# A change to a kernel

A Trainium2 kernel in raw Bass. Each change is traced through the code before it is run; then its result is given, and at the end why.

## The inputs

The reference program's inputs, by name, type and shape:

~~~text
L0_attn_x: float32 [8, 512, 128]
L0_attn_w_in: float32 [128, 128]
L0_attn_log_lambda: float32 [128]
L0_attn_w_out: float32 [128, 128]
L0_attn_D_skip: float32 [128]
L0_attn_ln1_g: float32 [128]
L0_attn_ln1_b: float32 [128]
L0_attn_ln2_g: float32 [128]
L0_attn_ln2_b: float32 [128]
L0_attn_w1: float32 [256, 128]
L0_attn_b1: float32 [256]
L0_attn_w2: float32 [128, 256]
L0_attn_b2: float32 [128]
L0_ffn_router_w: float32 [8, 128]
L0_ffn_w1: float32 [8, 256, 128]
L0_ffn_w2: float32 [8, 128, 256]
L1_attn_Wq: float32 [128, 128]
L1_attn_Wk: float32 [128, 128]
L1_attn_Wv: float32 [128, 128]
L1_attn_Wo: float32 [128, 128]
L1_ffn_gate_w: float32 [128, 8]
L1_ffn_bias: float32 [8]
L1_ffn_up_w: float32 [8, 128, 512]
L1_ffn_up_b: float32 [8, 512]
L1_ffn_down_w: float32 [8, 512, 128]
L1_ffn_down_b: float32 [8, 128]
L1_ffn_sw_up: float32 [128, 512]
L1_ffn_sb_up: float32 [512]
L1_ffn_sw_down: float32 [512, 128]
L1_ffn_sb_down: float32 [128]
~~~

## The kernel

This version passes the check below. Parts that the changes do not touch are left out, as marked.

~~~python
import concourse.bass as bass
from concourse import mybir
from contextlib import ExitStack
F32 = mybir.dt.float32
F32R = mybir.dt.float32r
BF16 = mybir.dt.bfloat16
I32 = mybir.dt.int32
ALU = mybir.AluOpType
ACT = mybir.ActivationFunctionType
AX = mybir.AxisListType
P = 128
B, T = 8, 512
TB = T // P
NT = B * TB
E = 8
F0 = 2
F1 = 4
H, DH = 16, 8
HG = 4
# ... lines 20 to 24 left out
SLOTS = sum(GS)
BODIES = SLOTS // (2 * TB)
RINGB = 4
G = H // HG
SLAB = P // HG
EPS = 1e-5
ZR = 8
NEG = -1e30
BIG = 3e38
LOW = -50.0
VEC = ['L0_attn_log_lambda', 'L0_attn_D_skip', 'L0_attn_ln1_g', 'L0_attn_ln1_b', 'L0_attn_ln2_g',
# ... lines 36 to 41 stand in the diff
    eng.wait_ge(sem, count)
    if not isinstance(count, int):
        eng.sem_inc(wait_apart.pace[eng.engine])
def setup(nc, s, A, sem, sb):
    nat = sb("nat", [P, 10, P])
    vrow = sb("vrow", [NVEC, P])
    uprow = sb("uprow", [E * F1, P])
    rtrow = sb("rtrow", [E, P])
    brow = sb("brow", [1, 2 * P + E])
    sel = sb("sel", [1, 3, P])
    one = sb("one", [1, P])
    stats = sb("stats", [P, NT, 6])
# ... lines 54 to 91 stand in the diff
            pool.memset(s.ident[:, :], 0.0).then_inc(cst, 1)
            pool.memset(s.identb[:, :], 0.0).then_inc(cst, 1)
            pool.memset(s.later[:, :], 0.0).then_inc(cst, 1)
            pool.memset(s.laterT[:, :], 0.0).then_inc(cst, 1)
            pool.memset(s.before[:, :], 1.0).then_inc(cst, 1)
            pool.memset(s.zero[:, :], 0.0).then_inc(cst, 1)
            pool.memset(s.keep[:, :], 1.0).then_inc(cst, 1)
            pool.wait_ge(cst, 7)
            pool.affine_select(out=s.before[:, :], in_=s.before[:, :], compare_op=ALU.is_gt, fill=0.0, base=0,
                               pattern=[[1, P]], channel_multiplier=-1).then_inc(cst, 1)
            for g in range(NG):
                pool.memset(s.keep[:, E * TB * FIRST[g]:E * TB * (FIRST[g] + GROUPS[g]):TB * GROUPS[g]], 0.0).then_inc(cst, 1)
            pool.memset(s.keep[:, E * NT:E * NT + 1], 0.0).then_inc(cst, 1)
            pool.memset(s.onesb[:, :], 1.0).then_inc(cst, 1)
            pool.iota(s.tileno[:, :], pattern=[[1, max(GS)]], base=0, channel_multiplier=0, allow_small_or_imprecise_dtypes=True).then_inc(cst, 1)
            for m in (s.ident, s.identb):
# ... lines 108 to 114 left out
                pool.memset(s.rev[:, e:e + 1], float(E - e)).then_inc(cst, 1)
            pool.memset(s.eps1[:, :], EPS).then_inc(cst, 1)
            pool.memset(s.eps2[:, :], EPS * EPS).then_inc(cst, 1)
            pool.memset(s.low[:, :], LOW).then_inc(cst, 1)
            pool.memset(one[:, :], 1.0).then_inc(cst, 1)
            pool.memset(sel[:, :, :], 0.0).then_inc(cst, 1)
            pool.wait_ge(cst, CONSTANTS)
            selv = sel[:, :, :].rearrange("p r (g c) -> p r g c", g=HG)
            pool.memset(selv[:, 0, :, DH:2 * DH], -1.0).then_inc(cst2, 1)
            pool.memset(selv[:, 1, :, 2 * DH:3 * DH], -1.0).then_inc(cst2, 1)
            pool.memset(selv[:, 1, :, 3 * DH:3 * DH + 2], 1.0).then_inc(cst2, 1)
# ... lines 126 to 150 stand in the diff
                ins.then_inc(chain, 1)
# ... lines 152 to 176 stand in the diff
            pe.transpose(at(4, 0, NVEC), vrow[:, :], s.ident[0:NVEC, 0:NVEC]).then_inc(turned, 1)
            pe.transpose(at(5, 0, E * F1), uprow[:, :], s.ident[0:E * F1, 0:E * F1]).then_inc(turned, 1)
            pe.transpose(at(6, 0, E), rtrow[:, :], s.ident[0:E, 0:E]).then_inc(turned, 1)
            for a, b in ((0, P), (2 * P, 2 * P + E)):
# ... lines 181 to 193 stand in the diff
    for j in range(TB):
        m = dve.bn_stats(s.st[:, j, :], s.X[:, bass.ds(TB * b + j, 1), :])
    m.then_inc(st_ready, 1)
    wait_apart(dve, st_ready, b + (B * k + 1))
    if isinstance(b, int):
        for j in range(TB):
            m = dve.bn_aggr(s.mv[:, TB * b + j, :], s.st[:, j, :])
        m.then_inc(mv_ready, 2)
        return
    for j in range(TB):
        m = dve.bn_aggr(s.mvt[:, j, :], s.st[:, j, :])
    m.then_inc(mv_ready, 1)
    dve.wait_ge(mv_ready, 2 * b + (2 * B * k + 1))
    dve.tensor_copy(s.mv[:, bass.ds(TB * b, TB), :], s.mvt[:, :, :]).then_inc(mv_ready, 1)
STDS = (0, 2, 2, 4)
EARLY = TB * 3
def scale_roots(act, s, k):
    st_ready, mv_ready, std_ready, done = s.stats_sems
    tiles = slice(0, EARLY if k == 2 else NT)
    act.wait_ge(mv_ready, 2 * B * k + 2 * (EARLY // TB if k == 2 else B))
    act.activation(s.std[:, tiles], s.mv[:, tiles, 1], ACT.Sqrt, bias=s.eps1[:, :]).then_inc(std_ready, 1)
    if k == 0:
        act.activation(s.std2[:, :], s.mv[:, :, 1], ACT.Sqrt, bias=s.eps2[:, :], scale=1.0 + EPS).then_inc(std_ready, 1)
def scales(dve, s, k):
    st_ready, mv_ready, std_ready, done = s.stats_sems
    tiles = slice(0, EARLY if k == 2 else NT)
    dve.wait_ge(std_ready, STDS[k] + 1)
    dve.reciprocal(s.rstd[:, tiles], s.std[:, tiles]).then_inc(done, 1)
    if k == 0:
        dve.wait_ge(std_ready, 2)
        dve.reciprocal(s.rr[:, :], s.std2[:, :]).then_inc(done, 1)
    dve.wait_ge(done, STDS[k] + 1 + (k == 0))
# ... lines 226 to 236 left out
def top_of(dve, s, link, g, k, layer=0):
# ... lines 238 to 243 left out
    link(dve.tensor_reduce(top, L, AX.X, ALU.max))
    link(dve.tensor_tensor(hot, L, bc(top), ALU.is_equal))
    link(dve.tensor_tensor(hot, hot, rev, ALU.mult))
    link(dve.tensor_reduce(gt, hot, AX.X, ALU.max))
# ... lines 248 to 253 left out
def rank(pe, s, g, ps, layer=0):
# ... lines 255 to 257 left out
    pe.matmul(ps[:, 0:n], s.before[:, :], Mb, start=True, stop=True)
    pe.matmul(ps[:, n:2 * n], s.onesb[:, :], Mb, start=True, stop=True).then_inc(s.rank_ps, 1)
def read_rank(dve, s, g, ps, layer=0):
    dve.wait_ge(s.rank_ps, NG * layer + g + 1)
    n = E * TB * GROUPS[g]
    dve.tensor_copy(s.rk[:, 0:2 * n], ps[:, 0:2 * n]).then_inc(s.rank_read, 1)
def place(dve, s, link, g, layer=0):
# ... lines 265 to 269 left out
    before, inside = s.rk[:, 0:n], s.rk[:, n:2 * n]
# ... lines 271 to 278 left out
    link(dve.tensor_tensor_scan(ends, s.keep[:, E * NT:E * NT + E], tot, 0.0, ALU.mult, ALU.add))
# ... lines 280 to 287 left out
    link(dve.tensor_reduce(s.tef[0:1, slots], cmp, AX.X, ALU.add))
    link(dve.tensor_scalar(s.te[0:1, slots], s.tef[0:1, slots], float(E - 1), None, ALU.min))
    for k in range(2):
        hot, gt = s.hot[:, k, tiles, :], s.gt[:, tiles]
        link(dve.tensor_tensor(hot, hot, pos, ALU.mult))
        link(dve.tensor_reduce(gt, hot, AX.X, ALU.add))
# ... lines 294 to 305 left out
def lru_block(nc, s, A, sem, sb):
    def pair(name, shape):
        return [sb(f"{name}{k}", shape) for k in range(2)]
# ... lines 309 to 313 left out
    zeros, zeros_ready = spare[:, (2 * F0 + 2) * T:(2 * F0 + 2) * T + ZR * P], sem("zeros_ready")
    st2, mv2, sd2 = pair("st2", [P, TB, 6]), pair("mv2", [P, TB, 2]), pair("sd2", [P, TB])
    nm1, nmx = sb("nm1", [P, NT]), sb("nmx", [P, NT])
# ... lines 317 to 320 left out
    q = {n: sem(n + "_l") for n in names}
    bank = lambda k: s.ps[:, 512 * k:512 * k + 512]
    psT, psU, psX, psO = ([bank(2 * n), bank(2 * n + 1)] for n in range(4))
# ... lines 324 to 327 left out
    jobs = []
    for half, W in enumerate((s.w1T[:, :, :].rearrange("p e (c d) -> p (e c) d", c=F0), s.w2T[:, :, :])):
        for c in range(0, E * F0, 4):
            jobs.append(([s.stage[:, E * F0 * half + c + k, :] for k in range(4)],
                         W[:, c:c + 4, :].rearrange("p c d -> p (c d)")))
    job_bank = (psX[B % 2], psT[B % 2])
    with nc.Block() as block:
        @block.sync
        def _(sp):
            sp.wait_ge(zeros_ready, 1)
            for g, x in enumerate(s.xslots):
                sp.dma_start(x.rearrange("(p a n) d -> p a (n d)", a=GS[g] // ZR, n=ZR),
                             zeros.unsqueeze(1).broadcast_to([P, GS[g] // ZR, ZR * P])).then_inc(s.zeroed, 16)
            sp.dma_start(s.stage[:, 0:2 * E, :], A['L0_ffn_w1'].rearrange("e (c p) d -> p (e c) d", p=P)).then_inc(s.w0_in, 16)
            sp.dma_start(s.stage[:, 2 * E:4 * E, :].rearrange("p (e c) f -> p e (c f)", e=E),
                         A['L0_ffn_w2'].rearrange("e p f -> p e f")).then_inc(s.w0_in, 16)
            sp.dma_start(s.up[:, :, :], A['L1_ffn_up_w'].rearrange("e p f -> p e f")).then_inc(s.w1_in, 16)
            sp.dma_start(s.down[:, :, :], A['L1_ffn_down_w'].rearrange("e (c p) d -> p (e c) d", p=P)).then_inc(s.w1_in, 16)
            sp.wait_ge(s.zeroed, 16 * NG)
        @block.vector
        def _(dve):
# ... lines 349 to 359 left out
            def second_stats(b):
                k = b % 2
                dve.wait_ge(q["x1_ready"], b + 1)
                for j in range(TB):
                    w = dve.bn_stats(st2[k][:, j, :], x1[k][:, j, :])
                link(w)
                for j in range(TB):
                    w = dve.bn_aggr(mv2[k][:, j, :], st2[k][:, j, :])
# ... lines 368 to 376 left out
            def finish(b):
                dve.wait_ge(q["xb_ready"], b + 1)
                dve.wait_ge(q["mlp_ready"], b + 1)
                dve.tensor_tensor(s.X[:, tiles(b), :].rearrange("p j d -> p (j d)"), psO[b % 2], flat(xb[b % 2]), ALU.add)\
                   .then_inc(q["x_done"], 1)
            def third_scale(b):
                dve.wait_ge(q["sdx_ready"], b + 1)
                link(dve.reciprocal(s.rstd[:, tiles(b)], s.std[:, tiles(b)]))
                dve.scalar_tensor_tensor(nmx[:, tiles(b)], s.mv[:, tiles(b), 0], -1.0, s.rstd[:, tiles(b)], ALU.mult, ALU.mult)\
# ... lines 386 to 390 left out
            def turned(g):
                dve.wait_ge(q["w_turned"], g + 1)
                dve.tensor_copy(jobs[g][1], job_bank[1]).then_inc(q["w_odd"], 1)
            def turn(t):
# ... lines 395 to 409 left out
                if t == B:
                    turned(1)
                if t == B + 1:
                    turned(7)
                if before:
                    finish(t - 1)
                if t == B:
                    turned(3)
                    turned(5)
                if t + 1 < B:
                    recurrence(t + 1)
                if t == RANK - 1:
                    logits(t - 2)
                    dve.wait_ge(q["logit_read"], t - 1)
                    top_of(dve, s, link, 0, 0)
# ... lines 425 to 431 stand in the diff
                turn(t)
            logits(B - 1)
            s.linked = link.count
        @block.gpsimd
        def _(pool):
            def norm(b):
                if b >= 2:
                    pool.wait_ge(q["x1_ready"], b - 1)
                for j in range(TB):
                    t = TB * b + j
                    w = pool.tensor_scalar(u0[b % 2][:, j, :], s.X[:, t, :], s.mv[:, t, 0:1], s.rstd[:, t:t + 1],
                                           ALU.subtract, ALU.mult)
                w.then_inc(q["u0_ready"], 1)
            def outer(b):
# ... lines 446 to 451 left out
                pool.tensor_tensor(xb[k][:, :, :], xb[k][:, :, :], s.X[:, tiles(b), :], ALU.add).then_inc(q["xb_ready"], 1)
            pool.memset(zeros, 0.0).then_inc(zeros_ready, 1)
            pool.wait_ge(s.stats_sems[3], 2)
# ... lines 455 to 468 left out
        def _(act):
            def first_norm(b):
                for j in range(TB):
                    t = TB * b + j
                    w = act.activation(n1[b % 2][:, j, :], s.X[:, t, :], ACT.Identity, bias=nm1[:, t:t + 1], scale=s.rr[:, t:t + 1])
                w.then_inc(q["n1_ready"], 1)
            def input_(b):
                act.wait_ge(q["u_turned"], b + 1)
                act.activation(u1[b % 2][:, :], psT[b % 2], ACT.Identity, bias=s.vec[:, B1V:B1V + 1],
                               scale=s.vec[:, G1:G1 + 1]).then_inc(q["u1_ready"], 1)
            def turned_in(g):
                act.wait_ge(q["w_turned"], g + 1)
                act.copy(jobs[g][1], job_bank[0]).then_inc(q["w_even"], 1)
            def turn(t):
                here, before, third = t < B, 1 <= t <= B, t >= 2
                if before:
                    k = (t - 1) % 2
                    act.wait_ge(q["h_turned"], t)
                    act.activation(h[k][:, :], psT[k], ACT.Identity, bias=s.vec[:, B2V:B2V + 1],
                                   scale=s.vec[:, G2:G2 + 1]).then_inc(q["h_ready"], 1)
                if third:
                    b = t - 2
                    act.wait_ge(s.stats_sems[1], 2 * B + 2 * b + 2)
                    act.activation(s.std[:, tiles(b)], s.mv[:, tiles(b), 1], ACT.Sqrt, bias=s.eps1[:, :]).then_inc(q["sdx_ready"], 1)
                if before:
                    k = (t - 1) % 2
                    for c, ps in enumerate((psU[k], psX[k])):
                        act.wait_ge(q["hid_ready"], F0 * (t - 1) + c + 1)
                        w = act.activation(hm[k][:, c, :], ps, ACT.Relu, bias=s.vec[:, HB + c:HB + c + 1])
                    w.then_inc(q["hm_ready"], 1)
                if t == B:
                    turned_in(0)
# ... lines 501 to 506 left out
                if t == B + 1:
                    turned_in(6)
                if third:
                    act.wait_ge(q["nmx_ready"], b + 1)
                    for j in range(TB * b, TB * b + TB):
                        w = act.activation(s.XN[:, j, :], s.X[:, j, :], ACT.Identity, bias=nmx[:, j:j + 1], scale=s.rstd[:, j:j + 1])
                    w.then_inc(q["xn_ready"], 1)
                if t == B:
                    turned_in(2)
                if third:
                    act.wait_ge(q["xn_turned"], b + 1)
                    act.activation(s.xs[t % 2][:, :], psU[t % 2], ACT.Identity).then_inc(q["xs_ready"], 1)
                if t == B:
# ... lines 520 to 526 stand in the diff
            first_norm(1)
            for t in range(TURNS):
                turn(t)
        @block.tensor
        def _(pe):
            def turn_rows(source, ps, done):
                for j in range(TB):
                    w = pe.transpose(ps[:, j * P:j * P + P], source[:, j, :], s.ident[:, :])
                w.then_inc(done, 1)
            def weight_rows(g):
                if g >= 2:
                    pe.wait_ge(q["w_odd" if g % 2 else "w_even"], g // 2)
                for k, source in enumerate(jobs[g][0]):
                    w = pe.transpose(job_bank[g % 2][:, k * P:k * P + P], source, s.ident[:, :])
                w.then_inc(q["w_turned"], 1)
            def project(b):
                pe.wait_ge(q["u1_ready"], b + 1)
                pe.matmul(psU[b % 2], s.winT[:, :], u1[b % 2][:, :], start=True, stop=True).then_inc(q["up_ready"], 1)
            def turn(t):
# ... lines 546 to 554 left out
                if before:
# ... lines 556 to 558 left out
                    for c, ps in enumerate((psU[k], psX[k])):
                        pe.matmul(ps, s.m1T[:, P + c * P:2 * P + c * P], h[k][:, :], start=True, stop=True).then_inc(q["hid_ready"], 1)
# ... lines 561 to 611 left out
def normalise(dve, s, nb, mu, r, i, chain, count):
    tiles = bass.ds(TB * i, TB)
    dve.tensor_copy(mu[:, :], s.mv[:, tiles, 0])
    dve.tensor_copy(r[:, :], s.rstd[:, tiles])
    dve.tensor_copy(nb[:, :, :], s.X[:, tiles, :]).then_inc(chain, 1)
# ... lines 617 to 621 left out
def route(nc, s, sem):
    tag = "_route"
    nb_ready, turned, xs_ready, xn_ready, logit_ready, logit_read, xf_done, chain = (
        sem(n + tag) for n in ("nb_ready", "turned", "xs_ready", "xn_ready", "logit_ready", "logit_read", "xf_done", "chain"))
# ... lines 626 to 628 left out
    psT = [s.ps[:, 512 * k:512 * k + 512] for k in two]
    psL = [s.ps[:, 512 * (2 + k):512 * (2 + k) + TB * E].rearrange("p (j e) -> p j e", e=E) for k in two]
    psR = [s.ps[:, 512 * (4 + g):512 * (4 + g) + 512] for g in range(NG)]
    with nc.Block() as block:
        @block.vector
        def _(dve):
            def norm(b, k):
                dve.wait_ge(turned, b + 1)
# ... lines 637 to 642 left out
            scales(dve, s, 3)
# ... lines 644 to 653 left out
            wide = [P, NT, E]
# ... lines 655 to 671 left out
            link(dve.tensor_tensor(s.top[:, :, :], s.top[:, :, :], s.gt[:, :].unsqueeze(1).broadcast_to([P, 2, NT]), ALU.mult))
# ... lines 673 to 679 left out
        def _(act):
            act.sem_inc(xn_ready, 2)
            scale_roots(act, s, 3)
            with act.Fori(0, B // 2) as i:
                for k in two:
# ... lines 685 to 687 left out
                    act.wait_ge(turned, b + 3)
# ... lines 689 to 704 left out
        def _(pe):
            def turn(b, k):
                pe.wait_ge(nb_ready, b + 1)
                for j in range(TB):
                    m = pe.transpose(psT[k][:, j * P:j * P + P], nb[k][:, j, :], s.ident[:, :])
                m.then_inc(turned, 1)
            def logits(b, k):
                pe.wait_ge(xs_ready, b + 1)
                pe.wait_ge(logit_read, b + 1)
                for j in range(TB):
                    m = pe.matmul(psL[k][:, j, :], xs[k][:, j * P:j * P + P], s.gateW[:, :], start=True, stop=True)
                m.then_inc(logit_ready, 1)
            pe.sem_inc(turned, 2)
# ... lines 718 to 728 left out
class Sums:
    def __init__(self, sem, layer):
        self.gathered = [sem(f"gathered{w}_{layer}") for w in range(RINGB)]
        self.combined, self.chain, self.links, self.layer = sem(f"combined_{layer}"), sem(f"chain_sums_{layer}"), 0, layer
# ... lines 733 to 743 left out
def combine(dve, s, sums, b, x_done=None):
# ... lines 745 to 753 left out
    xs = s.X[:, TB * b:TB * b + TB, :]
# ... lines 755 to 757 left out
    if sums.layer == 1:
        link(dve.tensor_tensor(acc, acc, s.SH[:, TB * b:TB * b + TB, :], ALU.add))
        link(dve.tensor_reduce(s.mu[0][:, :], acc, AX.X, ALU.max, apply_absolute_value=True))
# ... lines 761 to 769 left out
def experts(nc, s, sem, layer, out=None):
    tag = "x" + str(layer)
    def sems(name, count):
        return [sem(f"{name}{k}{tag}") for k in range(count)]
# ... lines 774 to 780 left out
    sums = s.sums = Sums(sem, layer)
    x_load, loaded, w_ready = s.x_load, 16 * BODIES * layer, sem("w_ready" + tag)
    (x_turned, xT_ready, hid_ready, gelu_done, y_ready, yb_ready) = (
        sem(n + tag) for n in ("x_turned", "xT_ready", "hid_ready", "gelu_done", "y_ready", "yb_ready"))
    x_done = None
    if layer == 1:
        gb_ready, gT_ps, gT_ready, sh_ready, sg_done, sy_ready, sy_read, x_done, x_out = (
            sem(n + tag) for n in ("gb_ready", "gT_ps", "gT_ready", "sh_ready", "sg_done", "sy_ready", "sy_read", "x_done", "x_out"))
    NC = F0 if layer == 0 else F1
    bank = lambda k: s.ps[:, 512 * k:512 * k + 512]
    psT, psY, psH = [bank(0), bank(1)], [bank(2), bank(3)], [bank(4 + k) for k in range(RING)]
    psG, psS = s.ps[0:E + 1, 512 * 6:512 * 7], bank(7)
# ... lines 793 to 805 left out
    with nc.Block() as block:
        @block.sync
        def _(sp):
            def loads(g, n):
# ... lines 810 to 818 left out
            for g in range(NG):
                sp.wait_ge(scattered[g], 16 * 2 * TB * GROUPS[g] * (layer + 1))
                loads(g, 0)
                if g > 0:
                    stores(g - 1, GB[g - 1] - 1)
                with sp.Fori(0, GB[g] - 1) as n:
                    loads(g, n + 1)
                    stores(g, n)
            stores(NG - 1, GB[NG - 1] - 1)
            if layer == 1:
                for b in range(B):
                    sp.wait_ge(x_done, b + 1)
                    sp.dma_start(out[b].rearrange("(j p) d -> p j d", p=P), s.X[:, TB * b:TB * b + TB, :]).then_inc(x_out, 16)
# ... lines 832 to 844 left out
        def _(act):
            act.sem_inc(gelu_done, RING)
            def shared(b):
                for c in range(NC):
# ... lines 849 to 851 left out
                    act.activation(s.hs[b % 2][:, c, :], psH[c % 2], ACT.Gelu, bias=s.vec[:, SBU + c:SBU + c + 1]).then_inc(sg_done, 1)
# ... lines 853 to 881 left out
        def _(dve):
# ... lines 883 to 890 left out
            def turned(i, r):
# ... lines 892 to 959 left out
        def _(pe):
# ... lines 961 to 970 left out
            def shared_first(b, c):
                pe.wait_ge(sg_done, NC * b + (c + 1))
                pe.matmul(psH[c % 2], s.swup[:, c * P:c * P + P], s.xf[:, T * b:T * b + T], start=True, stop=True).then_inc(sh_ready, 1)
# ... lines 974 to 1047 left out
def attention(nc, s, sem, sb):
# ... lines 1049 to 1052 left out
    q = {n: sem(n + "_t") for n in names}
    qk_in = [sem(f"qk_in{g}") for g in range(G)]
    kept = [sem(f"kept{k}") for k in range(2)]
# ... lines 1056 to 1065 left out
    st_ready, mv_ready, std_ready, done = s.stats_sems
    nb, xs = s.nb[0], s.xs[0]
    bank = lambda k: s.ps[:, 512 * k:512 * k + 512]
# ... lines 1069 to 1072 left out
    NU, TWO_TILES = len(units), 3
# ... lines 1074 to 1077 left out
    with nc.Block() as block:
# ... lines 1079 to 1108 left out
        def _(pool):
            def norm_in(b, used):
                wait_apart(pool, q["turned"], used)
                tiles = bass.ds(TB * b, TB)
                pool.tensor_copy(s.mu[0][:, :], s.mv[:, tiles, 0]).then_inc(q["ln_in"], 1)
                pool.tensor_copy(s.r[0][:, :], s.rstd[:, tiles]).then_inc(q["ln_in"], 1)
                pool.tensor_copy(nb[:, :, :], s.X[:, tiles, :]).then_inc(q["ln_in"], 1)
# ... lines 1116 to 1176 left out
        def _(dve):
# ... lines 1178 to 1180 left out
            dve.tensor_copy(KZ[:, :, :].rearrange("p h (t c) -> p (h t) c", c=P),
                            s.zero[:, :].unsqueeze(1).broadcast_to([P, H * TB, P])).then_inc(q["slabs"], 1)
            dve.wait_ge(q["slabs"], 2)
            for g in range(HG):
                rows = slab(g)
                dve.tensor_scalar(KZ[rows, g:H:HG, :].rearrange("p h (t c) -> p h t c", c=P),
                                  s.zero[rows, :].unsqueeze(1).unsqueeze(1).broadcast_to([SLAB, G, TB, P]), s.sgn[rows, 2:3], None, ALU.add)\
                   .then_inc(q["slabs"], 1)
            dve.tensor_copy(identr[:, :], s.ident[:, :])
            dve.tensor_copy(Mc[:, :, :], s.zero[:, :].unsqueeze(1).broadcast_to([P, TB, P])).then_inc(q["slabs"], 1)
            scales(dve, s, 2)
            normalise(dve, s, nb, s.mu[1], s.r[1], 0, q["ln_in"], 1).then_inc(q["nb_ready"], 1)
            dve.wait_ge(q["slabs"], 7)
            def lower(b, k, ps):
                dve.wait_ge(q["high_ready"], 2 * b + (k + 1))
                dve.scalar_tensor_tensor(low[k][:, :], high[k][:, :].bitcast(F32), -1.0, ps, ALU.mult, ALU.add)\
                   .then_inc(q["p_ready"], 1)
            def maxima(n, gg, u):
                dve.wait_ge(q["s_ready"], NU * n + (u + 1))
                odd = (NU * gg + u) % 2
                ps = s.ps[:, 1024 * odd:1024 * odd + 1024]
                top = m[:, HG * gg:HG * gg + HG, :]
                if u == TWO_TILES:
                    tops = top[:, :, 0:3:2].rearrange("p g t -> p t g")
                    w = dve.tensor_reduce(tops, ps.rearrange("p (t g k) -> p t g k", t=2, g=HG), AX.X, ALU.max)
                else:
                    w = dve.tensor_reduce(top[:, :, (TB + 1, 3, TB, None, 1)[u]],
                                          ps.rearrange("p (t g k) -> p g t k", t=2, g=HG), AX.XY, ALU.max)
                w.then_inc(q["s_read"], 1)
            def negate(n, gg):
# ... lines 1211 to 1216 left out
                hi, lo = rows[:, :, :, 3 * DH], rows[:, :, :, 3 * DH + 1]
# ... lines 1218 to 1223 left out
            def divide(pair, half):
                dve.wait_ge(q["ot_ps"], pair + 1)
                v = MISC.rearrange("p (t l c) -> p t l c", l=2, c=2 * DH)
                dve.reciprocal(s.rd[:, :, :], v[:, :, :, DH]).then_inc(q["rd_ready"], 1)
                dve.wait_ge(q["rd_ready"], pair + 1)
                dst = AT[:, :, :].rearrange("p t (g a l d) -> p (t g) a l d", g=HG, a=2, l=2)[:, :, half, :, :]
                dve.tensor_tensor(dst, v[:, :, :, 0:DH], s.rd[:, :, :].unsqueeze(3).broadcast_to([P, TB * HG, 2, DH]), ALU.mult)\
                   .then_inc(q["a_ready"], 1)
            def finish(b):
                dve.wait_ge(q["wo_ps"], b + 1)
                out = s.X[:, bass.ds(TB * b, TB), :]
# ... lines 1235 to 1238 left out
            def body(b, first, last):
                more = not last
                for gg in range(G):
# ... lines 1242 to 1265 left out
                    elif gg == 0 and not first:
# ... lines 1267 to 1270 left out
                    elif gg == 3:
                        next_stats(b - 1)
                if first:
                    dve.wait_ge(std_ready, STDS[3])
                    dve.reciprocal(s.rstd[:, EARLY:NT], s.std[:, EARLY:NT]).then_inc(done, 1)
# ... lines 1276 to 1292 left out
        def _(act):
            act.sem_inc(q["e_ready"], 2)
            scale_roots(act, s, 2)
            def to_xs(b):
                act.wait_ge(q["turned"], b + 1)
                act.activation(xs[:, :], MISC, ACT.Identity).then_inc(q["xs_ready"], 1)
            def upper(b, k, ps):
# ... lines 1300 to 1302 left out
                act.activation(high[k][:, :], ps, ACT.Identity).then_inc(q["high_ready"], 1)
# ... lines 1304 to 1306 left out
            def exps(n, gg, first, end):
                for c in range(first, end):
# ... lines 1309 to 1311 left out
                    act.activation(Pb[:, NCH * (gg % 2) + c, :], bank(4 + c % 2), ACT.Exp, bias=s.low[:, :], scale=DH ** -0.5)\
# ... lines 1313 to 1346 left out
            act.activation(s.std[:, EARLY:NT], s.mv[:, EARLY:NT, 1], ACT.Sqrt, bias=s.eps1[:, :]).then_inc(std_ready, 1)
# ... lines 1348 to 1356 left out
        def _(pe):
            def turn_in(b):
                pe.wait_ge(q["nb_ready"], b + 1)
                for j in range(TB):
                    w = pe.transpose(MISC[:, j * P:j * P + P], nb[:, j, :], s.ident[:, :])
                w.then_inc(q["turned"], 1)
            def project(b, k, ps):
                pe.wait_ge(q["xs_ready"], b + 1)
                pe.matmul(ps, s.qkT[:, 1 if k == KEY else 0, :], xs[:, :], start=True, stop=True).then_inc(q["p_ps"], 1)
# ... lines 1366 to 1369 left out
            def row_scores(n, gg, u, b):
# ... lines 1371 to 1373 left out
                for k, (qt, kt) in enumerate(units[u]):
                    ps = bank(2 * ((NU * gg + u) % 2) + k).rearrange("p (g k) -> p g k", g=HG)
                    last = pe.matmul(ps, Q[:, gg, qt * P:qt * P + P], KZ[:, HG * gg:HG * gg + HG, kt * P:kt * P + P],
                                     start=True, stop=qt != kt)
                    if qt == kt:
                        last = pe.matmul(ps, s.identb[:, :], s.later[:, :].unsqueeze(1).broadcast_to([P, HG, P]),
# ... lines 1380 to 1386 left out
            def weights(n, gg, first, end, masked):
                if first == 0:
                    pe.wait_ge(q["q2_ready"], n + 1)
                for c in range(first, end):
                    pe.wait_ge(q["e_ready"], NCH * n + (c + 1))
                    ps = bank(4 + c % 2)
                    for g, kt, col in chunks[c]:
                        w = pe.matmul(ps[:, col:col + T - kt * P], KZ[:, HG * gg + g, kt * P:kt * P + P],
                                      Q2[gg % 2][:, kt * P:T], start=True, stop=not masked)
                        if masked:
                            w = pe.matmul(ps[:, col:col + P], s.identb[:, :], s.laterT[:, :], start=False, stop=True)
# ... lines 1398 to 1412 left out
            def turn(pair):
                pe.wait_ge(q["o_ready"], pair + 1)
                for t in range(TB):
                    w = pe.transpose(MISC[:, t * P:t * P + P], OT[:, t * P:t * P + P], s.ident[:, :])
                w.then_inc(q["ot_ps"], 1)
            def turn_out(b):
                pe.wait_ge(q["a_ready"], 2 * b + 2)
                for t in range(TB):
                    w = pe.transpose(MISC[:, t * P:t * P + P], AT[:, t, :], s.ident[:, :])
# ... lines 1422 to 1427 left out
            def body(b, first, last, ahead):
                more = not last
                for gg in range(G):
# ... lines 1431 to 1460 left out
                    if n1:
                        if gg == 0 and more:
                            pe.wait_ge(q["p_ready"], 2 * b + 4)
                        elif gg == 1 and not first:
                            pe.wait_ge(q["af_ready"], b)
                        elif gg == 2 and not first:
                            pe.wait_ge(q["x_done"], b)
                        elif gg == 3 and ahead:
                            pe.wait_ge(q["xs_ready"], b + 3)
                        elif gg == 3:
# ... lines 1471 to 1479 left out
                    elif gg == 0 and before:
# ... lines 1481 to 1491 left out
                    elif gg == 1 and not first:
                        pe.wait_ge(q["q2_ready"], n + 2)
                        output(b - 1)
                    elif gg == 2 and more:
                        pe.wait_ge(q["a_ready"], 2 * b + 1)
                        values_in(b + 1)
                    elif gg == 3 and ahead:
# ... lines 1499 to 1527 left out
def build(nc, A, out):
    with ExitStack() as ctx:
        def allocator(stack):
            return lambda name, shape, dt=F32: stack.enter_context(nc.sbuf_tensor(name, shape, dt))
        def sem(name):
            return ctx.enter_context(nc.semaphore(name))
        sb = allocator(ctx)
        wait_apart.pace = {e.engine: sem(f"pace_{n}") for n, e in
                     (("dve", nc.vector), ("sp", nc.sync), ("pool", nc.gpsimd))}
        def own_buffers(stage):
            with ExitStack() as own:
                stage(nc, s, sem, allocator(own))
# ... lines 1540 to 1546 stand in the diff
        s.junk, s.low = sb("junk", [P, 1]), sb("low", [P, 1])
        s.vec, s.upb, s.rT, s.gateW = sb("vec", [P, NVEC]), sb("upb", [P, E * F1]), sb("rT", [P, E]), sb("gateW", [P, E])
        s.bcast, s.sgn, s.lam = sb("bcast", [P, 2 * P + E]), sb("sgn", [P, 3]), sb("lam", [P, T])
        s.dskip, s.winT, s.m1T, s.m2T = sb("dskip", [P, P]), sb("winT", [P, P]), sb("m1T", [P, 3 * P]), sb("m2T", [P, 4 * P])
        s.zero = sb("zero", [P, P])
        s.before, s.onesb = sb("before", [P, P], BF16), sb("onesb", [P, P], BF16)
        s.keep, s.tileno = sb("keep", [P, E * NT + E]), sb("tileno", [1, max(GS)])
        s.xslots, s.yslots = ([nc.dram_tensor(f"{n}slots{g}", (GS[g] * P, P), F32, kind="Internal").ap() for g in range(NG)]
                              for n in "xy")
        s.zeroed, s.w0_in, s.w1_in = sem("slots_zeroed"), sem("w0_in"), sem("w1_in")
        s.x_load = [sem(f"x_load{r}") for r in range(2)]
        s.stats_sems = [sem(f"stats_{n}") for n in ("st", "mv", "std", "done")]
        s.warmed = sem("warmed")
        s.route_sems = [sem(f"route_{n}") for n in ("exp_in", "exp_ready", "mb_ready", "rank_ps")]
        s.mb_ready, s.rank_ps = s.route_sems[2:4]
        s.rank_read, s.placed, s.route_chain = (sem(n) for n in ("rank_read", "placed", "route_chain"))
        s.scattered = [sem(f"scattered{g}") for g in range(NG)]
        s.qkT = sb("qkT", [P, 2, P])
        s.down9 = sb("down9", [E + 1, P])
        s.up, s.down = sb("up", [P, E, F1 * P]), sb("down", [P, E * F1, P])
        s.swup, s.swdn = sb("swup", [P, F1 * P]), sb("swdn", [P, F1, P])
        s.st, s.mvt, s.mv = sb("st", [P, TB, 6]), sb("mvt", [P, TB, 2]), sb("mv", [P, NT, 2])
        s.std, s.std2, s.rstd, s.rr = (sb(n, [P, NT]) for n in ("std", "std2", "rstd", "rr"))
# ... lines 1570 to 1573 left out
        def ffn(layer, start):
            with ExitStack() as own:
                fs = allocator(own)
                s.XN = fs(f"XN{layer}", [P, NT, P])
                if layer == 1:
                    s.xf = fs("xf", [P, B * T])
                    s.SH = fs("SH", [P, NT, P])
                    s.hs = [fs(f"hs{k}", [P, F1, T]) for k in range(2)]
                    s.wg = fs("wg", [P, 2, NT, E])
                s.L, s.hot = fs(f"L{layer}", [P, NT, E]), fs(f"hot{layer}", [P, 2, NT, E])
                s.gt = fs(f"gt{layer}", [P, NT])
                s.gate9, s.gb = fs(f"gate9{layer}", [P, NT, E + 1]), fs(f"gb{layer}", [P, TB, E + 1])
                s.gT, s.te = fs(f"gT{layer}", [E + 1, T]), fs(f"te{layer}", [1, SLOTS], I32)
                s.tef, s.cmp = fs(f"tef{layer}", [1, SLOTS]), fs(f"cmp{layer}", [1, max(GS), E])
                s.Mb = fs(f"Mb{layer}", [P, E * NT], BF16)
                s.C, s.tot, s.ends = fs(f"C{layer}", [P, E * NT]), fs(f"tot{layer}", [P, NG * E]), fs(f"ends{layer}", [P, NG * E])
# ... lines 1590 to 1598 left out
                experts(nc, s, sem, layer, out)
        s.top, s.slot = sb("top", [P, 2, NT]), sb("slot", [P, 2, NT], I32)
        s.acc, s.YG = sb("acc", [P, TB, P]), sb("YG", [P, RINGB * TB, 2, P])
        with ExitStack() as early:
# ... lines 1603 to 1605 left out
            def first_stages():
                own_buffers(lambda nc, s, sem, sb: setup(nc, s, A, sem, sb))
                own_buffers(lambda nc, s, sem, sb: lru_block(nc, s, A, sem, sb))
            ffn(0, first_stages)
        own_buffers(attention)
        ffn(1, lambda: route(nc, s, sem))
_INS = ['L0_attn_x', 'L0_attn_w_in', 'L0_attn_log_lambda', 'L0_attn_w_out', 'L0_attn_D_skip', 'L0_attn_ln1_g', 'L0_attn_ln1_b', 'L0_attn_ln2_g', 'L0_attn_ln2_b', 'L0_attn_w1', 'L0_attn_b1', 'L0_attn_w2', 'L0_attn_b2', 'L0_ffn_router_w', 'L0_ffn_w1', 'L0_ffn_w2', 'L1_attn_Wq', 'L1_attn_Wk', 'L1_attn_Wv', 'L1_attn_Wo', 'L1_ffn_gate_w', 'L1_ffn_bias', 'L1_ffn_up_w', 'L1_ffn_up_b', 'L1_ffn_down_w', 'L1_ffn_down_b', 'L1_ffn_sw_up', 'L1_ffn_sb_up', 'L1_ffn_sw_down', 'L1_ffn_sb_down']
def kernel(**inputs):
# ... lines 1614 to 1619 left out
    for name in _INS:
        a = _np.ascontiguousarray(inputs[name])
        arrays[f"in_{name}_dram"] = a
        args[name] = nc.dram_tensor(f"in_{name}_dram", a.shape, _mybir.dt.from_np(a.dtype), kind="ExternalInput").ap()
# ... lines 1624 to 1627 left out
~~~

## The check

Each version is built for the chip and then run in the instruction-level simulator with its race detector on. The run must end, and the outputs must be finite and agree with the reference within bounds. A version can fail by a data race, a semaphore race, a deadlock, NaN or inf, wrong values, a read of memory that it has not written, or a refusal by the build. The simulator fills memory that was never written with NaN and refuses most reads of bytes that still belong to an earlier tile.

## Change 1, to the kernel above

~~~diff
--- before.py
+++ after.py
@@ -36,6 +36,8 @@
        'L0_attn_ln2_b', 'L0_attn_b1', 'L1_ffn_sb_up']
 LAM, DSK, G1, B1V, G2, B2V, HB, SBU = 0, 1, 2, 3, 4, 5, 6, 8
 NVEC = 12
+PIECES = 4
+PIECE = NT // PIECES
 class Shared:
     pass
 def wait_apart(eng, sem, count):
@@ -54,38 +56,29 @@
     lamc = sb("lamc", [P, 2])
     win = sb("win", [P, P])
     x_in = s.x_in
-    w_in = sem("w_in")
+    w_soon, w_late = sem("w_soon"), sem("w_late")
     cst, cst2, chain, lam_in, win_r = (sem(n) for n in ("cst", "cst2", "chain_setup", "lam_in", "win_r"))
     turned, evac_a, evac_v = sem("turned"), sem("evac_a"), sem("evac_v")
     jobs = [([nat[:, k, :] for k in (1, 2, 3)], s.m1T[:, :]),
+            ([win[:, :]], s.winT[:, :]),
             ([nat[:, k, :] for k in (4, 5, 8, 9)], s.m2T[:, :]),
-            ([nat[:, k, :] for k in (6, 7)], s.qkT[:, :, :].rearrange("p k (d h) -> p k h d", h=H)),
-            ([win[:, :]], s.winT[:, :])]
-    HEADS = 2
+            ([nat[:, k, :] for k in (6, 7)], s.qkT[:, :, :].rearrange("p k (d h) -> p k h d", h=H))]
+    SCALED, MIXED, HEADS = 1, 2, 3
     with nc.Block() as block:
         @block.sync
         def _(sp):
-            sp.dma_start(s.X[:, :, :], A['L0_attn_x'].rearrange("b (j p) d -> p (b j) d", p=P)).then_inc(x_in, 16)
-            for k, name in enumerate(VEC):
-                r = [0, 1, 2, 3, 4, 5, 6, 8][k]
-                a = A[name].rearrange("(c p) -> c p", p=P)
-                sp.dma_start(vrow[r:r + a.shape[0], :], a).then_inc(w_in, 16)
-            sp.dma_start(uprow[:, :], A['L1_ffn_up_b'].rearrange("e (c p) -> (e c) p", p=P)).then_inc(w_in, 16)
-            sp.dma_start(nat[:, 0, :], A['L0_attn_w_in']).then_inc(w_in, 16)
-            sp.dma_start(nat[:, 1, :], A['L0_attn_w_out']).then_inc(w_in, 16)
-            sp.dma_start(nat[:, 2:4, :], A['L0_attn_w1'].rearrange("(c p) d -> p c d", p=P)).then_inc(w_in, 16)
-            sp.dma_start(nat[:, 4:6, :], A['L0_attn_w2'].rearrange("p (c d) -> p c d", c=2)).then_inc(w_in, 16)
+            for k in range(PIECES):
+                sp.dma_start(s.X[:, PIECE * k:PIECE * k + PIECE, :].rearrange("p (b j) d -> p b j d", j=TB),
+                             A['L0_attn_x'][PIECE // TB * k:PIECE // TB * (k + 1)].rearrange("b (j p) d -> p b j d", p=P))\
+                  .then_inc(x_in[k], 16)
             for k, name in enumerate(['L1_attn_Wq', 'L1_attn_Wk', 'L1_attn_Wv', 'L1_attn_Wo']):
-                sp.dma_start(nat[:, 6 + k, :], A[name]).then_inc(w_in, 16)
-            sp.dma_start(rtrow[:, :], A['L0_ffn_router_w']).then_inc(w_in, 16)
-            sp.dma_start(brow[:, 0:P], A['L0_attn_b2'].rearrange("(a n) -> a n", a=1)).then_inc(w_in, 16)
-            sp.dma_start(brow[:, 2 * P:2 * P + E], A['L1_ffn_bias'].rearrange("(a n) -> a n", a=1)).then_inc(w_in, 16)
-            sp.dma_start(s.down9[0:E, :], A['L1_ffn_down_b']).then_inc(w_in, 16)
-            sp.dma_start(s.down9[E:E + 1, :], A['L1_ffn_sb_down'].rearrange("(a n) -> a n", a=1)).then_inc(w_in, 16)
-            sp.dma_start(s.gateW[:, :], A['L1_ffn_gate_w']).then_inc(w_in, 16)
-            sp.dma_start(s.swup[:, :], A['L1_ffn_sw_up']).then_inc(w_in, 16)
-            sp.dma_start(s.swdn[:, :, :], A['L1_ffn_sw_down'].rearrange("(c p) d -> p c d", p=P)).then_inc(w_in, 16)
-        loads = len(VEC) + 17
+                sp.dma_start(nat[:, 6 + k, :], A[name]).then_inc(w_late, 16)
+            sp.dma_start(s.down9[0:E, :], A['L1_ffn_down_b']).then_inc(w_late, 16)
+            sp.dma_start(s.down9[E:E + 1, :], A['L1_ffn_sb_down'].rearrange("(a n) -> a n", a=1)).then_inc(w_late, 16)
+            sp.dma_start(s.gateW[:, :], A['L1_ffn_gate_w']).then_inc(w_late, 16)
+            sp.dma_start(s.swup[:, :], A['L1_ffn_sw_up']).then_inc(w_late, 16)
+            sp.dma_start(s.swdn[:, :, :], A['L1_ffn_sw_down'].rearrange("(c p) d -> p c d", p=P)).then_inc(w_late, 16)
+        SOON, LATE = len(VEC) + 8, 9
         CONSTANTS = 20 + NG + E
         @block.gpsimd
         def _(pool):
@@ -126,25 +119,39 @@
             pool.memset(selv[:, 2, :, 3 * DH:3 * DH + 2], 1.0).then_inc(cst2, 1)
         @block.scalar
         def _(act):
-            act.wait_ge(evac_v, 2)
+            for k, name in enumerate(VEC):
+                r = [0, 1, 2, 3, 4, 5, 6, 8][k]
+                a = A[name].rearrange("(c p) -> c p", p=P)
+                act.dma_start(vrow[r:r + a.shape[0], :], a).then_inc(w_soon, 16)
+            act.dma_start(uprow[:, :], A['L1_ffn_up_b'].rearrange("e (c p) -> (e c) p", p=P)).then_inc(w_soon, 16)
+            act.dma_start(rtrow[:, :], A['L0_ffn_router_w']).then_inc(w_soon, 16)
+            act.dma_start(brow[:, 0:P], A['L0_attn_b2'].rearrange("(a n) -> a n", a=1)).then_inc(w_soon, 16)
+            act.dma_start(brow[:, 2 * P:2 * P + E], A['L1_ffn_bias'].rearrange("(a n) -> a n", a=1)).then_inc(w_soon, 16)
+            act.dma_start(nat[:, 0, :], A['L0_attn_w_in']).then_inc(w_soon, 16)
+            act.dma_start(nat[:, 1, :], A['L0_attn_w_out']).then_inc(w_soon, 16)
+            act.dma_start(nat[:, 2:4, :], A['L0_attn_w1'].rearrange("(c p) d -> p c d", p=P)).then_inc(w_soon, 16)
+            act.dma_start(nat[:, 4:6, :], A['L0_attn_w2'].rearrange("p (c d) -> p c d", c=2)).then_inc(w_soon, 16)
+            act.wait_ge(turned, 5)
+            act.copy(s.vec[:, :], s.ps[:, 4 * 512:4 * 512 + NVEC]).then_inc(evac_a, 1)
+            act.wait_ge(evac_a, 1)
             act.activation(lamc[:, 0:1], s.vec[:, LAM:LAM + 1], ACT.Sigmoid).then_inc(lam_in, 1)
-            for g in range(0, len(jobs), 2):
+            scale_roots(act, s, 0)
+            for g in (0, MIXED):
                 act.wait_ge(turned, 5 + g + 1)
-                w = P * len(jobs[g][0])
-                turned_in = s.ps[:, (g % 4) * 512:(g % 4) * 512 + w]
-                if g == HEADS:
-                    turned_in = turned_in.rearrange("p (k h d) -> p k h d", k=2, d=DH)
-                act.copy(jobs[g][1], turned_in).then_inc(evac_a, 1)
+                act.copy(jobs[g][1], s.ps[:, g * 512:g * 512 + P * len(jobs[g][0])]).then_inc(evac_a, 1)
         @block.vector
         def _(dve):
-            dve.wait_ge(x_in, 16)
-            for j in range(NT):
-                w = dve.bn_stats(stats[:, j, :], s.X[:, j, :])
-            w.then_inc(s.stats_sems[0], B)
-            dve.wait_ge(s.stats_sems[0], B)
-            for j in range(NT):
-                w = dve.bn_aggr(s.mv[:, j, :], stats[:, j, :])
-            w.then_inc(s.stats_sems[1], 2 * B)
+            for k in range(PIECES + 1):
+                if k < PIECES:
+                    dve.wait_ge(x_in[k], 16)
+                    for j in range(PIECE * k, PIECE * k + PIECE):
+                        w = dve.bn_stats(stats[:, j, :], s.X[:, j, :])
+                    w.then_inc(s.stats_sems[0], B // PIECES)
+                if k > 0:
+                    dve.wait_ge(s.stats_sems[0], B // PIECES * k)
+                    for j in range(PIECE * (k - 1), PIECE * k):
+                        w = dve.bn_aggr(s.mv[:, j, :], stats[:, j, :])
+                    w.then_inc(s.stats_sems[1], 2 * B // PIECES)
             n = [0]
             def chained(ins):
                 n[0] += 1
@@ -152,25 +159,28 @@
                 dve.wait_ge(chain, n[0])
             bank = lambda k, w: s.ps[:, k * 512:k * 512 + w]
             dve.wait_ge(turned, 5)
-            dve.tensor_copy(s.vec[:, :], bank(4, NVEC)).then_inc(evac_v, 1)
             dve.tensor_copy(s.upb[:, :], bank(5, E * F1)).then_inc(evac_v, 1)
             dve.tensor_copy(s.rT[:, :], bank(6, E)).then_inc(evac_v, 1)
             dve.tensor_copy(s.bcast[:, :], bank(7, 2 * P + E)).then_inc(evac_v, 1)
-            dve.tensor_copy(s.sgn[:, :], s.ps[:, 4 * 512 + 64:4 * 512 + 67]).then_inc(evac_v, 1)
-            dve.wait_ge(evac_v, 5)
+            dve.tensor_copy(s.sgn[:, :], s.ps[:, 5 * 512 + 64:5 * 512 + 67]).then_inc(evac_v, 1)
+            dve.wait_ge(evac_v, 4)
+            dve.wait_ge(evac_a, 1)
             dve.wait_ge(lam_in, 1)
             chained(dve.memset(s.lam[:, :], 1.0))
             chained(dve.tensor_scalar(s.lam[:, :], s.lam[:, :], lamc[:, 0:1], None, ALU.mult))
             chained(dve.tensor_scalar(lamc[:, 1:2], lamc[:, 0:1], -1.0, 1.0, ALU.mult, ALU.add))
             dve.tensor_scalar(win[:, :], nat[:, 0, :], lamc[:, 1:2], None, ALU.mult).then_inc(win_r, 1)
             dve.tensor_scalar(s.dskip[:, :], s.ident[:, :], s.vec[:, DSK:DSK + 1], None, ALU.mult).then_inc(chain, 1)
-            for g in range(1, len(jobs), 2):
+            scales(dve, s, 0)
+            for g in (SCALED, HEADS):
                 dve.wait_ge(turned, 5 + g + 1)
-                w = P * len(jobs[g][0])
-                dve.tensor_copy(jobs[g][1], s.ps[:, (g % 4) * 512:(g % 4) * 512 + w]).then_inc(evac_v, 1)
+                turned_in = s.ps[:, g * 512:g * 512 + P * len(jobs[g][0])]
+                if g == HEADS:
+                    turned_in = turned_in.rearrange("p (k h d) -> p k h d", k=2, d=DH)
+                dve.tensor_copy(jobs[g][1], turned_in).then_inc(evac_v, 1)
         @block.tensor
         def _(pe):
-            pe.wait_ge(w_in, 16 * loads)
+            pe.wait_ge(w_soon, 16 * SOON)
             pe.wait_ge(cst, CONSTANTS)
             pe.wait_ge(cst2, 4)
             at = lambda k, a, b: s.ps[:, k * 512 + a:k * 512 + b]
@@ -181,13 +191,15 @@
                 pe.matmul(at(7, a, b), one[:, :], brow[:, a:b], start=True, stop=True)
             pe.matmul(at(7, P, 2 * P), one[:, :], one[:, :], start=True, stop=True).then_inc(turned, 1)
             for r in range(3):
-                m = pe.matmul(at(4, 64 + r, 65 + r), sel[:, r, :], one[:, 0:1], start=True, stop=True)
+                m = pe.matmul(at(5, 64 + r, 65 + r), sel[:, r, :], one[:, 0:1], start=True, stop=True)
             m.then_inc(turned, 1)
             for g, (sources, _) in enumerate(jobs):
-                if g == len(jobs) - 1:
+                if g == SCALED:
                     pe.wait_ge(win_r, 1)
+                elif g == MIXED:
+                    pe.wait_ge(w_late, 16 * LATE)
                 for k, src in enumerate(sources):
-                    m = pe.transpose(at(g % 4, k * P, k * P + P), src, s.ident[:, :])
+                    m = pe.transpose(at(g, k * P, k * P + P), src, s.ident[:, :])
                 m.then_inc(turned, 1)
 def batch_stats(dve, s, b, k):
     st_ready, mv_ready, std_ready, done = s.stats_sems
@@ -425,7 +437,6 @@
                     top_of(dve, s, link, 0, 1)
                 if t == RANK:
                     place(dve, s, link, 0)
-            scales(dve, s, 0)
             dve.scalar_tensor_tensor(nm1[:, :], s.mv[:, :, 0], -1.0, s.rr[:, :], ALU.mult, ALU.mult).then_inc(q["nm1_ready"], 1)
             recurrence(0)
             for t in range(TURNS):
@@ -520,7 +531,6 @@
                     turned_in(4)
                 if t + 2 < B:
                     first_norm(t + 2)
-            scale_roots(act, s, 0)
             act.wait_ge(q["nm1_ready"], 1)
             first_norm(0)
             input_(0)
@@ -1540,7 +1550,7 @@
         s = Shared()
         s.ps = ctx.enter_context(nc.psum_tensor("ps", [P, 8 * 512], F32))
         s.X = sb("X", [P, NT, P])
-        s.x_in = sem("x_in")
+        s.x_in = [sem(f"x_in{k}") for k in range(PIECES)]
         s.ident, s.identb = sb("ident", [P, P]), sb("identb", [P, P], BF16)
         s.later, s.laterT = sb("later", [P, P], BF16), sb("laterT", [P, P], BF16)
         s.rev, s.eps1, s.eps2 = sb("rev", [P, E]), sb("eps1", [P, 1]), sb("eps2", [P, 1])
~~~

### Trace

1. The hunks, in order.
- `PIECES = 4`, `PIECE = 8` (NT = 32).
- `w_in` becomes `w_soon` and `w_late`; `jobs` reordered to m1T, winT, m2T, qkT (banks 0 to 3); the X load is four DMAs on `x_in[k]`; SP keeps nine late loads; `SOON, LATE = 16, 9`.
- ScalarE issues the early loads, copies `s.vec` from bank 4, runs `scale_roots(act, s, 0)` and evacuates jobs 0 and 2.
- VectorE statistics run piece by piece.
- VectorE drops the `s.vec` copy, reads `s.sgn` from bank 5, runs `scales(dve, s, 0)` and evacuates jobs 1 and 3.
- TensorE waits on `w_soon`, writes `sel` products to bank 5, waits on `win_r` at g = 1 and `w_late` at g = 2.
- `scales` and `scale_roots` for k = 0 leave `lru_block`.
- `s.x_in` becomes four semaphores.

2. X loads. Piece k writes tiles 8k to 8k+7 and reads batches `PIECE // TB * k` = 2k to 2k+1. k = 0: tiles 0..7, batches 0..1; k = 3: tiles 24..31, batches 6..7. Both sides have shape [128, 2, 4, 128], with the partition in dim 0 on the SBUF side. Each DMA has its own semaphore and a wait at 16. The printed lines show `x_in` only in `setup` and `build`; uses in the left-out lines cannot be seen.

3. DMA counts. ScalarE: 8 `VEC` loads, `uprow`, `rtrow`, two `brow`, four `nat` loads: 16 = `len(VEC) + 8`. SP: 4 + 5 = 9 = `LATE`. The sum 25 equals the old `len(VEC) + 17`. The waits are at 256 and 144, the full totals, so no partial count meets them. All are plain float32 copies; the Trainium skill, DMA: Bandwidth & Descriptors, gives SP and ACT as the two issuers of hardware-generated DMAs and says only the full increment means the data landed.

4. Does a job read data before its load? Job 0 reads `nat` 1, 2, 3: all on `w_soon`. Job 1 reads `win`, after `pe.wait_ge(win_r, 1)`. Job 2 reads `nat` 4, 5 (soon) and 8, 9 (late), after `pe.wait_ge(w_late, 16 * LATE)`. Job 3 reads `nat` 6, 7 behind the same wait. VectorE reads `nat[:, 0, :]` after `dve.wait_ge(turned, 5)`, and TensorE raises `turned` only past its `w_soon` wait. `down9`, `gateW`, `swup` and `swdn` are covered by the `w_late` wait inside this block.

5. Statistics loop. k = 0: `bn_stats` on tiles 0..7, st = 2. k = 1: tiles 8..15, st = 4; wait st ≥ 2; `bn_aggr` on 0..7, mv = 4. k = 2: wait ≥ 4, aggregate 8..15, mv = 8. k = 4: no stats; wait ≥ 8; aggregate 24..31, mv = 16. The totals are 8 = B and 16 = 2B, matching `b + (B * k + 1)` in `batch_stats` and `2 * B + 2 * b + 2` in `lru_block`. Can different increments meet the wait at 2? All come from VectorE, whose queue is strict FIFO by the Trainium skill, PSUM — Partial Sum Buffer, so the value 2 is first reached by piece 0.

6. PSUM banks. `turned` runs 1, 2, 3 (banks 4, 5, 6), 4 (bank 7), 5 (the `sel` products). The `uprow` transpose fills bank 5 columns 0..31; `sel` writes columns 64..66, each with `start=True`. The same PSUM page says the start flag clears bits and not data, so columns 0..31 survive. After `turned` ≥ 5, ScalarE reads bank 4 only and VectorE reads banks 5, 6, 7; reads by two engines would collide only within one bank, and the move of `sgn` out of bank 4 separates them. TensorE meanwhile writes banks 0..3. Job g raises `turned` to 6 + g: ScalarE reads bank 0 at 6 and bank 2 at 8, VectorE bank 1 at 7 and bank 3 at 9. No bank is written twice among the jobs. The HEADS view: 256 columns as k = 2, d = 8 gives h = 16, matching `qkT` viewed with `h=H`.

7. `s.vec`. `act.copy(...).then_inc(evac_a, 1)`, then `act.wait_ge(evac_a, 1)` before the Sigmoid reads column `LAM`. VectorE reads column `DSK` after `dve.wait_ge(evac_a, 1)`. Later increments of `evac_a` come from the job copies further down the same ScalarE queue, so 1 always means the `vec` copy. `evac_v` reaches 4 with upb, rT, bcast, sgn, and the wait is 4. The destination is float32 SBUF [128, 12], the source 12 PSUM columns: legal for ScalarE.

8. `scale_roots(act, s, 0)` in `setup`. It waits mv ≥ `2 * B` = 16, the last aggregate. It reads `s.eps1` and `s.eps2`, written by GpSimd memsets on `cst`. Is that ordered? The memsets stand before `pool.wait_ge(cst, CONSTANTS)`; `pe.wait_ge(cst, CONSTANTS)` precedes every `turned` increment; `act.wait_ge(turned, 5)` precedes the roots. The chain holds. `s.std`, `s.std2`, `s.rstd`, `s.rr` are allocated with the outer `sb` before `ffn` is called. The Trainium skill, ScalarE: Activation LUTs, says the compiler back end places a table load before each activation that needs one, which covers Sigmoid followed by Sqrt.

9. `scales(dve, s, 0)`: wait std ≥ 1, reciprocal (done = 1), wait std ≥ 2, reciprocal (done = 2), wait done ≥ 2. The counts are those of before, only earlier. Lines 226 to 236 are left out; whether the tail of `scales` continues there cannot be seen.

10. Can the waits form a cycle? VectorE: stats need only `x_in`; then `turned` 5, which needs `w_soon`, issued at the top of ScalarE with no wait before. `lam_in` precedes `scale_roots` on ScalarE. `win_r` is raised before `scales` on VectorE, so TensorE passes g = 1. ScalarE's mv ≥ 16 is met before VectorE reaches any wait on ScalarE. ScalarE raises std before it waits on `turned` 6 and 8; VectorE waits on 7 and 9 after `scales`. Every wait has a producer that does not depend on it.

11. Waits removed from `lru_block`. VectorE loses std ≥ 1, 2 and done ≥ 2; `nm1` reads `s.rr` and `s.mv`, and `dve.wait_ge(done, 2)` now runs earlier on the same engine. GpSimd keeps `pool.wait_ge(s.stats_sems[3], 2)` before reading `rstd`. ScalarE loses mv ≥ 16 but keeps `act.wait_ge(q["nm1_ready"], 1)`, raised after that done wait, which covers `s.rr` and X in `first_norm`. The later overwrite of `s.std` on ScalarE follows the same wait, hence the reciprocals.

12. No fault was found: counts add up, banks are split by engine, and the waits are acyclic. The riskiest new access is ScalarE reading bank 4 while VectorE evacuates; `s.ps[:, 5 * 512 + 64:5 * 512 + 67]` with `at(5, 64 + r, 65 + r)` closes it. Next comes the earlier read of `eps1` and `eps2`, closed by `act.wait_ge(turned, 5)`. The version is expected to pass.

Verdict before the run: it passes the check (chance of passing: 85 in 100).

### Result

The version passed the check.

## Why change 1 passed

A near version failed with a data race:

~~~text
PsumBankConflict: PSUM bank conflict (core 0): Activation READ(ps) and the earlier DVE READ(ps) both use PSUM bank 4, partitions 0-31, and nothing orders them: the earlier instruction is DVE instruction #68 and engine Activation is only synchronized with DVE instructions through #0.
Prior Instruction I-218 : DVE TensorCopy out=[dt.float32@sgn_set:[[3, 128], [1, 3]]] in=[dt.float32@ps_set+2112:[[4096, 128], [1, 3]]]  update:S[evac_v]++1
Current Instruction I-130 : ACT TensorCopy wait:S[turned]>=5 out=[dt.float32@vec_set:[[12, 128], [1, 12]]] in=[dt.float32@ps_set+2048:[[4096, 128], [1, 12]]]  update:S[evac_a]++1
~~~

From that version to this one:

~~~diff
--- before.py
+++ after.py
@@ -163,5 +163,5 @@
             dve.tensor_copy(s.rT[:, :], bank(6, E)).then_inc(evac_v, 1)
             dve.tensor_copy(s.bcast[:, :], bank(7, 2 * P + E)).then_inc(evac_v, 1)
-            dve.tensor_copy(s.sgn[:, :], s.ps[:, 4 * 512 + 64:4 * 512 + 67]).then_inc(evac_v, 1)
+            dve.tensor_copy(s.sgn[:, :], s.ps[:, 5 * 512 + 64:5 * 512 + 67]).then_inc(evac_v, 1)
             dve.wait_ge(evac_v, 4)
             dve.wait_ge(evac_a, 1)
@@ -192,5 +192,5 @@
             pe.matmul(at(7, P, 2 * P), one[:, :], one[:, :], start=True, stop=True).then_inc(turned, 1)
             for r in range(3):
-                m = pe.matmul(at(4, 64 + r, 65 + r), sel[:, r, :], one[:, 0:1], start=True, stop=True)
+                m = pe.matmul(at(5, 64 + r, 65 + r), sel[:, r, :], one[:, 0:1], start=True, stop=True)
             m.then_inc(turned, 1)
             for g, (sources, _) in enumerate(jobs):
~~~

The exposed spot is PSUM bank 4. The change moves the `s.vec` evacuation to ScalarE, `act.copy(s.vec[:, :], s.ps[:, 4 * 512:4 * 512 + NVEC])`, released by `turned` ≥ 5, the same count that releases VectorE's copies. Nothing orders the two engines there.

The rule comes from the Trainium skill, PSUM — Partial Sum Buffer: two engines on one bank and quadrant collide, reads against reads and disjoint columns included. The message agrees.

The near version left the `sel` products in bank 4. I-218 reads `ps_set+2112` (2048 + 64) into `sgn` on VectorE, and I-130 reads `ps_set+2048` into `vec` on ScalarE. In the original kernel these `sgn` lines were safe because VectorE read both `vec` and `sgn`, and ScalarE read nothing from bank 4; its `act.wait_ge(evac_v, 2)` guarded only its use of `s.vec` and did not cover the `sgn` copy, the fifth on `evac_v`.

This version writes `at(5, 64 + r, 65 + r)` and reads `s.ps[:, 5 * 512 + 64:5 * 512 + 67]`. Bank 4 then has ScalarE as its only reader and bank 5 VectorE. In bank 5, columns 64..66 are clear of the 32 `uprow` columns, `start=True` clears bits and not data, and `dve.wait_ge(turned, 5)` follows the last `sel` matmul. On the chip: not run.

The trace in hindsight. Step 6 decided it: it split the readers by bank and named the move of `sgn` out of bank 4, the access on which the near version failed.

Steps 2 and 9 rested on left-out lines: other uses of `x_in` and a possible tail of `scales`. Step 8's chain through `pe.wait_ge(cst, CONSTANTS)` takes the total of `cst` increments on trust, since some of them are left out. The pass settles these three for the simulator. Step 8's table load between Sigmoid and Sqrt came from a skill page; on the chip it is not run.

To carry over. When one PSUM evacuation moves from VectorE to ScalarE, list every access by another engine to that bank and quadrant, reads and writes, disjoint columns included, and check that each is ordered against it, for example by a semaphore, or move it to another bank or, if it is a read, to the same engine.
